# A change to a kernel

A Trainium2 kernel in Tile. Each change is traced through the code before it is run; then its result is given, and at the end why.

## The reference

~~~python
import numpy as np
import jax
import jax.numpy as jnp
def _softmax(x, axis=-1):
    return jax.nn.softmax(x, axis=axis)
def _gelu(x):
    return jax.nn.gelu(x, approximate=True)
def _silu(x):
    return jax.nn.silu(x)
def _sigmoid(x):
    return jax.nn.sigmoid(x)
def _layernorm(x, axis=-1, eps=1e-05):
    m = jnp.mean(x, axis=axis, keepdims=True)
    v = jnp.var(x, axis=axis, keepdims=True)
    return (x - m) / jnp.sqrt(v + eps)
def _scatter_add(tgt, idx, src, axis=0):
    return tgt.at[idx].add(src)
def _segment_sum(src, seg, n):
    return jax.ops.segment_sum(src, seg, n)
kernel_name = 'mk_gnn_preln_d1_gnn_r8_06bf6d'
def setup_inputs(seed: int=0):
    np.random.seed(seed)
    _w = jnp.asarray
    def _rec_inputs():
        import jax
        import jax.numpy as jnp
        _gk = jax.random.key(seed)
        x = -0.0003713 + 1 * jax.random.normal(jax.random.fold_in(_gk, 1), (12500, 256), jnp.float32)
        _s = jax.random.randint(jax.random.fold_in(_gk, 2), (100000,), 0, 12500, jnp.int32)
        _d = jax.random.randint(jax.random.fold_in(_gk, 3), (100000,), 0, 12500, jnp.int32)
        _loop = jnp.arange(12500, dtype=jnp.int32)
        src = jnp.concatenate([_s, _d, _loop])
        dst = jnp.concatenate([_d, _s, _loop])
        _o = jnp.argsort(dst, stable=True)
        src = src[_o]
        dst = dst[_o]
        edge_type_8 = jax.random.randint(jax.random.fold_in(_gk, 12), (212500,), 0, 8, jnp.int32)
        return (x, src, dst, edge_type_8)
    x, src, dst, edge_type_8 = _rec_inputs()
    def _L0_gnn_setup():
        import jax, jax.numpy as jnp
        import numpy as np
        N_NODES = 6250
        N_EDGES = 100000
        IN_FEAT = 256
        OUT_FEAT = 256
        NUM_RELS = 8
        ALPHA = 0.5
        key = jax.random.key(seed)
        k1, k2, k3, k4, k5, k6 = jax.random.split(key, 6)
        x = jax.random.normal(k1, (N_NODES, IN_FEAT), dtype=jnp.float32)
        edge_index = jax.random.randint(k2, (2, N_EDGES), 0, N_NODES, dtype=jnp.int64)
        edge_type = jax.random.randint(k3, (N_EDGES,), 0, NUM_RELS, dtype=jnp.int64)
        gain = float(np.sqrt(2.0))
        lim_w = gain * float(np.sqrt(6.0 / (IN_FEAT + OUT_FEAT)))
        weight = jax.random.uniform(k4, (NUM_RELS, IN_FEAT, OUT_FEAT), dtype=jnp.float32, minval=-lim_w, maxval=lim_w)
        loop_weight = jax.random.uniform(k5, (IN_FEAT, OUT_FEAT), dtype=jnp.float32, minval=-lim_w, maxval=lim_w)
        h_bias = jnp.zeros((OUT_FEAT,), dtype=jnp.float32)
        return {'edge_index': edge_index, 'x': x, 'edge_type': edge_type, 'weight': weight, 'h_bias': h_bias, 'loop_weight': loop_weight}
    _L0_gnn_all = _L0_gnn_setup()
    _L0_gnn_in = {k: v for k, v in _L0_gnn_all.items() if k in ('weight', 'h_bias', 'loop_weight')}
    del _L0_gnn_all
    return {'x': x, 'src': src, 'dst': dst, 'edge_type_8': edge_type_8, 'L0_gnn_weight': _L0_gnn_in['weight'], 'L0_gnn_h_bias': _L0_gnn_in['h_bias'], 'L0_gnn_loop_weight': _L0_gnn_in['loop_weight']}
def reference(x, src, dst, edge_type_8, L0_gnn_weight, L0_gnn_h_bias, L0_gnn_loop_weight):
    import jax
    import jax.numpy as jnp
    def _L0_gnn_ref(edge_index, x, edge_type, weight, h_bias, loop_weight):
        import jax, jax.numpy as jnp
        import numpy as np
        N_NODES = 6250
        N_EDGES = 100000
        IN_FEAT = 256
        OUT_FEAT = 256
        NUM_RELS = 8
        ALPHA = 0.5
        num_nodes = x.shape[0]
        src, dst = (edge_index[0], edge_index[1])
        hx = jnp.einsum('ni,rio->rno', x, weight)
        msg = hx[edge_type, src]
        agg = jax.ops.segment_sum(msg, dst, num_segments=num_nodes)
        node_repr = agg * jnp.asarray(ALPHA, x.dtype) ** 0.5
        node_repr = node_repr + h_bias
        loop_message = x @ loop_weight
        node_repr = node_repr + loop_message * jnp.asarray(1.0 - ALPHA, x.dtype) ** 0.5
        return node_repr
    edge_index = jnp.stack([src, dst])
    h = jnp.maximum(_layernorm(x, axis=-1), 0.0)
    x = x + _L0_gnn_ref(edge_index, h, edge_type_8, L0_gnn_weight, L0_gnn_h_bias, L0_gnn_loop_weight)
    return x
_drawn_inputs = setup_inputs
def setup_inputs(seed=0):
    import zlib
    import numpy as np
    out = dict(_drawn_inputs(seed))
    spreads = {'L0_gnn_h_bias': (0.0, 0.31)}
    factors = {}
    for name, (base, spread) in spreads.items():
        noise = np.random.default_rng([zlib.crc32(name.encode()), seed]).standard_normal(out[name].shape)
        drawn = base * np.exp(spread * noise) if base else spread * noise
        out[name] = jnp.asarray(drawn.astype(out[name].dtype))
    for name, factor in factors.items():
        out[name] = (out[name] * factor).astype(out[name].dtype)
    return out
~~~

## The kernel

This version passes the check below. Parts that the changes do not touch are left out, as marked.

~~~python
import dataclasses
from contextlib import ExitStack
import concourse.bass as bass
import concourse.tile as tile
from concourse import mybir
from concourse.masks import make_identity, make_lower_triangular
from concourse._compat import with_exitstack
F32 = mybir.dt.float32
BF16 = mybir.dt.bfloat16
U8 = mybir.dt.uint8
I32 = mybir.dt.int32
AF = mybir.ActivationFunctionType
ALU = mybir.AluOpType
AX = mybir.AxisListType
PSUM = bass.MemoryType.PSUM
DRAM = bass.MemoryType.DRAM
SYNC_DEP = mybir.DependencyInfo(mybir.DependencyClass.Sync, mybir.DependencyReason.DATA)
DVE = mybir.EngineType.DVE
SP = mybir.EngineType.SP
ACT = mybir.EngineType.Activation
P = 128
EPS = 1e-5
ALPHA = 0.5
XG = 4
EDGES = 271
TURN = 16
RAW = 80
SPAN = TURN * EDGES
BEFORE = 6
WIDE = 312
SHIFT = 6
LASTS = 22
PLACES = 32
TURNS = 256
NEAR = 8
WIN = 22
TAPER = 2
REACH = ((0, 13), (5, 17))
GROUP = 128
SLOTS = 6
CLEARED = 3
RING = GROUP * SLOTS
MSGS = 66
AHEAD = 64
STARTED = 24
STEEP = 2
NARROW = 170
# ... lines 48 to 54 stand in the diff
HOLD = 8
FAR = 40
STORE = 44
COUNTERS = 4
LANDINGS = 68
QUAD = 4
LEAD = 4
PAIR = 2
LAG = 1
BANKS = 4
DELAY = 6
REST = 3
SOON = 8
BATCH = 4
SHARED = 3
ROWS = 6
STAGED = 10
FIRST = 4
LATE = -4
PREP = 232
LOADED = 20
EARLY = 30
HELD = 30
SETTLE = 4
ROOM = 5
SHARE = 1.15
OVERDUE = 24
REGS = 16
class Plan:
    def __init__(self, N, E):
        U = PAIR * P
        first = RAW * U
        self.NU = NU = -(-E // U) if E <= first else RAW + -(-(E - first) // EDGES)
        self.EU = E - (NU - 1) * U if E <= first else E - first - (NU - RAW - 1) * EDGES
        self.NB = NB = 1 + -(-max(0, NU - RAW) // P)
        self.NT = NU * PAIR - (1 if self.EU <= P else 0)
        self.rate = N / E * EDGES
        s = 6.5 * (E / 4) ** 0.5 + EDGES
        lines = [(U, 0), (EDGES, first - RAW * EDGES)]
        last = (1.05 * EDGES, 1.05 * (first - RAW * EDGES) - 0.05 * E - 0.8 * EDGES + s)
        self.low = [(a * N / E, (b - s) * N / E) for a, b in [*lines, last]]
        self.high = [(a * N / E, (b + s) * N / E) for a, b in lines]
        rest = N % GROUP if N > GROUP else 0
        self.skew = GROUP - rest if rest else 0
        self.starts = [0, *range(rest, N, GROUP)] if rest else list(range(0, N, GROUP))
        self.ends = self.starts[1:] + [N]
        self.NG = len(self.starts)
        self.last = [
            min([NU - 1, *(int((e + 2 - b) / a) + 1 for a, b in self.low)]) for e in self.ends]
        self.last[-1] = NU - 1
        self.first = [
            max(0, min(int((s - WIN - 2 - b) / a) for a, b in self.high) - 1) if s else 0
            for s in self.starts]
        self.blocks = [
            [k for k in range(1, NB)
             if max(a * (RAW + P * (k - 1)) + b for a, b in self.low) <= e + NEAR
             and max(a * min(NU - 1, RAW + P * k - 1) + b for a, b in self.high) + WIN + LASTS + 2 >= s]
            for s, e in zip(self.starts[::XG], self.starts[XG::XG] + [N])]
        self.typed = min([q for q, b in enumerate(self.blocks) if b], default=len(self.blocks))
        assert XG * self.typed >= SLOTS
def general_path(tc, x, src, dst, etype, bias, out, h32, w, wl, ident):
    nc = tc.nc
    N, D = x.shape
    E = src.shape[0]
    KC = D // P
    R = w.shape[2] // D
    with tc.tile_pool(name="gd", bufs=1, space=DRAM) as gd, \
            tc.tile_pool(name="gc", bufs=1) as gc, \
            tc.tile_pool(name="gs", bufs=1) as gs, \
            tc.tile_pool(name="gp", bufs=1, space=PSUM) as gp:
        hx = gd.tile([N * R, D], F32, name="hx")
        acc = gd.tile([N + P, D], F32, name="gacc")
        before = gc.tile([P, P], F32, name="before")
        make_lower_triangular(nc, before, val=1.0, diag=False)
        spare = gc.tile([P, 1], F32, name="spare")
        nc.gpsimd.iota(spare, pattern=[[0, 1]], base=N, channel_multiplier=1,
                       allow_small_or_imprecise_dtypes=True)
        bias_bc = gc.tile([P, D], F32, name="bias_bc")
        nc.sync.dma_start(
            bias_bc, bass.AP(tensor=bias.tensor, offset=bias.offset, ap=[[0, P], [1, D]]))
        def at(a, start, n):
            return a[start : start + n] if isinstance(start, int) else a[bass.ds(start, n)]
# ... lines 137 to 162 left out
        def edges(e0, n):
# ... lines 164 to 184 left out
            of = gs.tile([P, 1], I32, name="g_of")
            nc.vector.scalar_tensor_tensor(
                of[:n], c["s"][:n], float(R), c["t"][:n], op0=ALU.mult, op1=ALU.add)
            m = gs.tile([P, D], F32, name="g_m")
            nc.gpsimd.indirect_dma_start(
                out=m[:n], out_offset=None, in_=hx[:, :],
                in_offset=bass.IndirectOffsetOnAxis(ap=of[:n, 0:1], axis=0))
            ps = gp.tile([P, D], F32, name="g_ps")
            nc.tensor.matmul(ps[:n], same[:n, :n], m[:n], start=True, stop=True)
            ss = gs.tile([P, D], F32, name="g_ss")
            nc.vector.tensor_copy(ss[:n], ps[:n])
            nc.gpsimd.indirect_dma_start(
                out=acc[:, :], out_offset=bass.IndirectOffsetOnAxis(ap=to[:n, 0:1], axis=0),
                in_=ss[:n], in_offset=None, compute_op=ALU.add)
# ... lines 199 to 206 left out
def kernel_body(
    ctx: ExitStack,
    tc: tile.TileContext,
    x: bass.AP,
    src: bass.AP,
    dst: bass.AP,
    etype: bass.AP,
    weight: bass.AP,
    bias: bass.AP,
    loop_weight: bass.AP,
    out: bass.AP,
):
    nc = tc.nc
    N, D = x.shape
    E = src.shape[0]
    R = weight.shape[0]
    KC = D // P
    C = R * WIN
    narrow = R * max(n for _, n in REACH)
# ... lines 226 to 228 left out
    NT = plan.NT
    U = PAIR * P
    NU = plan.NU
    EU = plan.EU
    NB = plan.NB
# ... lines 234 to 247 left out
    low = const.tile([P, NB], F32, name="low")
    high = const.tile([P, NB], F32, name="high")
    counts = const.tile([P, NB], F32, name="counts")
# ... lines 251 to 263 left out
    NARROWED = max(0, (row_of(NU - 1)[1] + 1 - TAPER) // PAIR * PAIR)
    def reach_of(t):
        b, half, row = place_of(t)
        return REACH[half] if b < NB - 1 or NB > 1 and row < NARROWED else (0, WIN)
    def place_of(t):
        u, i = divmod(t, PAIR)
        half = 0 if PAIR * u + 1 == NT else PAIR - 1 - i
        b, row = row_of(u)
        return b, half, row
    with ExitStack() as main:
# ... lines 274 to 279 left out
        small = main.enter_context(tc.tile_pool(name="small", bufs=4))
        msgs = main.enter_context(tc.tile_pool(name="msgs", bufs=MSGS // PAIR))
        ohs = main.enter_context(tc.tile_pool(name="ohs", bufs=2 + LEAD // QUAD))
        early = main.enter_context(tc.tile_pool(name="early", bufs=1))
        marks = main.enter_context(tc.tile_pool(name="marks", bufs=1))
# ... lines 285 to 287 left out
        banks = [ps_e.tile([P, 512], F32, name=f"ps{i}") for i in range(BANKS)]
# ... lines 289 to 297 left out
        msg, oh, offsets, kind = {}, {}, {}, {}
# ... lines 299 to 319 left out
        def load_indices(b):
            nat = {name: ep.tile([P, WIDE + 1], I32, name=f"nat_{name}") for name in "std"}
            if b == 0:
                for name, a in (("s", src), ("d", dst), ("t", etype)):
                    nc.sync.dma_start(nat[name][:, :U], bass.AP(
                        tensor=a.tensor, offset=a.offset, ap=[[U, P], [1, U]]))
                return nat
            rows_ = min(P, NU - RAW - (b - 1) * P)
            first = RAW * U + (b - 1) * P * EDGES
            begins = [first + r * EDGES - BEFORE for r in range(rows_)]
            full = sum(e + WIDE + 1 <= E for e in begins)
            spans = [first + k * SPAN for k in range(-(-rows_ // TURN))]
            nat["spans"] = small.tile([P, 2], I32, name="spans")
            if b == NB - 1:
# ... lines 334 to 337 left out
            for name, a, more in (("s", src, 0), ("d", dst, 1), ("t", etype, 0)):
                if full:
                    nc.sync.dma_start(nat[name][:full, : WIDE + more], bass.AP(
# ... lines 341 to 348 left out
            for k, e in enumerate(spans):
                n = min(TURN, rows_ - k * TURN)
                both = 2 if e + SPAN < E else 1
                queue.dma_start(nat["spans"][k * TURN : k * TURN + n, :both], bass.AP(
                    tensor=dst.tensor, offset=dst.offset + e, ap=[[0, n], [SPAN, both]]))
            return nat
        def turned(got, cols, to):
            def turn():
                for i in range(PAIR):
                    half = slice(i * P, (i + 1) * P)
                    in_run("turns", nc.tensor.transpose(
                        pt[:, half], got[cols][:, half], ident), i == PAIR - 1)
# ... lines 361 to 382 left out
        def sources(b, got):
# ... lines 384 to 391 left out
            def spans():
# ... lines 393 to 397 left out
                nc.vector.tensor_scalar(
                    got["kept"], got["kept"], most, limit if b == NB - 1 else float(U),
# ... lines 400 to 467 left out
                at = small.tile([P, LASTS], I32, name="at")
# ... lines 469 to 477 left out
        def columns(b, got):
            halves = [(slice(i * P, (i + 1) * P), o, n)
                      for i, (o, n) in enumerate(REACH if b < NB - 1 or b else ((0, WIN), (0, WIN)))]
            tapered = b == NB - 1 and b > 0
            def bases():
                if b == 0:
                    got["first"] = got["d"][:, 0:1]
                else:
# ... lines 486 to 488 left out
                    got["first"] = small.tile([P, 1], F32, name="first")
                    nc.vector.tensor_tensor(got["first"], up, got["from_"], op=ALU.add)
                got["base"] = small.tile([P, 1], F32, name="base")
                nc.vector.tensor_scalar(
                    got["base"], got["first"], low[:, b : b + 1], high[:, b : b + 1],
# ... lines 494 to 498 left out
            def plain_from():
                work_tile(got, "there", 1)
                for h, o, _ in halves:
# ... lines 502 to 512 left out
            def plain_final():
                for h, o, _ in halves:
# ... lines 515 to 521 left out
            def offs():
# ... lines 523 to 525 left out
                for i, (_, o, _) in enumerate(halves):
# ... lines 527 to 530 left out
            def fits():
# ... lines 532 to 536 left out
                nc.vector.tensor_tensor(far[:, 0:1], got["first"], got["base"], op=ALU.subtract)
# ... lines 538 to 541 left out
                for i, least, greatest in (
                        (0, 0, WIN), (1, -NEAR, WIN), (2, 0, WIDE - U), (3, 0, WIDE - U)):
# ... lines 544 to 550 left out
            def moved():
                work_tile(got, "col", 2)
                for i, (h, _, _) in enumerate(halves):
# ... lines 554 to 556 left out
            def to():
                for i, (h, _, n) in enumerate(halves):
# ... lines 559 to 617 left out
        def shared(first, then, ready=lambda: True, wait=0):
            if done["tile"] is None:
                first()
                for _, f in then:
                    f()
                return
            jobs.append((first, list(then), ready, done["tile"] + wait, done["step"]))
        def advance(t):
            if active:
                at, f, _ = active[0]
# ... lines 628 to 635 left out
            for k, (first, then, ready, at, of_step) in enumerate(jobs):
                if ready() and (t is None or max(at, done["free"]) <= t):
                    jobs.pop(k)
                    first()
# ... lines 640 to 649 left out
        def prepare(b):
            got = {}
            return [
                lambda: got.update(load_indices(b)), *sources(b, got), *last_edges(b, got),
                *columns(b, got), *places(b, got), *(verdict(got) if b == NB - 1 else [])]
# ... lines 655 to 658 left out
            if (N - d) // P < XG and (N - d) % P:
                pieces.append((d + k * P, 1, N - d - k * P))
        def rows_of(a, i):
            d, k, n = pieces[i]
            return a[d : d + k * n].rearrange("(k p) d -> p k d", p=n)
        bunch = []
        def moments(rows_, n, then, begun=None):
            if not bunch:
                bunch.append(small.tile([P, 2 * BATCH, 6], F32, name="stats") if begun is None else begun)
                if n < P:
                    nc.vector.memset(bunch[0], 0.0)
            stats = bunch[0]
            here = rows_ if begun is None else rows_[:-SHARED]
            for row in rows_:
                k = sum(len(r) for r, _, _ in bunch[1:])
                if begun is None or len(bunch) - 1 < len(here):
                    in_run("stats", nc.vector.bn_stats(stats[:n, k, :], row), row is here[-1])
                bunch.append(([row], n, None))
            bunch.append(([], n, then))
        def moments_by_scalar(stats, rows_, first):
            n = len(rows_)
            slots = stats[:, first : first + n, :]
            nc.vector.memset(slots, 0.0)
            for k, row in enumerate(rows_):
                nc.scalar.activation(
                    unused, row, AF.Identity, scale=1.0 / D, accum_out=slots[:, k, 1:2])
            for k, row in enumerate(rows_):
                nc.scalar.activation(
                    unused, row, AF.Square, bias=slots[:, k, 1:2], scale=-1.0,
                    accum_out=slots[:, k, 2:3])
            nc.scalar.copy(slots[:, :, 4], slots[:, :, 1])
        def close():
            if not bunch:
                return []
            stats, parts = bunch[0], bunch[1:]
            bunch.clear()
            rows_ = [(row, n) for r, n, _ in parts for row in r]
            k = len(rows_)
            halves = stats[:, :k, :].rearrange("p k (h c) -> p k h c", h=2)
            both = small.tile([P, 2 * BATCH, 3], F32, name="both")
            nc.vector.tensor_tensor(both[:, :k, :], halves[:, :, 0, :], halves[:, :, 1, :], op=ALU.add)
            spread = small.tile([P, 2 * BATCH], F32, name="spread")
            nc.vector.tensor_tensor(
                spread[:, :k], halves[:, :, 0, 1], halves[:, :, 1, 1], op=ALU.subtract)
            nc.vector.scalar_tensor_tensor(
                spread[:, :k], spread[:, :k], D / 4.0, spread[:, :k], op0=ALU.mult, op1=ALU.mult)
            nc.vector.tensor_tensor(spread[:, :k], spread[:, :k], both[:, :k, 2], op=ALU.add)
            rstd = small.tile([P, 2 * BATCH], F32, name="rstd")
            nc.scalar.activation(rstd[:, :k], spread[:, :k], AF.Sqrt, bias=eps, scale=1.0 / (D * scale**2))
            shift = small.tile([P, 2 * BATCH], F32, name="shift")
            def after():
                nc.vector.reciprocal(rstd[:, :k], rstd[:, :k])
                nc.vector.scalar_tensor_tensor(
                    shift[:, :k], both[:, :k, 1], -0.5, rstd[:, :k], op0=ALU.mult, op1=ALU.mult)
                for j, (row, n) in enumerate(rows_):
                    nc.scalar.activation(
                        row, row, AF.Relu, bias=shift[:n, j : j + 1], scale=rstd[:n, j : j + 1])
                for _, _, then in parts:
                    if then is not None:
                        then()
            return [after]
        xts = {}
        def load_rows(i):
            if i < len(pieces):
                _, k, n = pieces[i]
                j = i % STAGED - ROWS
                if j < 0:
                    xts[i] = rowp.tile([P, XG, D], F32, tag="rows", name="xt")
                else:
                    xts[i] = w.rearrange("p c (a k d) -> p (c a) k d", k=XG, d=D)[:, j, :, :]
                nc.sync.dma_start(xts[i][:n, :k, :], rows_of(x, i))
        def norm_rows(i):
            d, k, n = pieces[i]
            xt = xts.pop(i)
            def rest():
                nc.sync.dma_start(rows_of(h32, i), xt[:n, :k, :])
                if i > 1:
                    load_rows(i + STAGED - 2)
            moments([xt[:n, j, :] for j in range(k)], n, rest)
        def room(t):
            both = msgs.tile([P, PAIR, D], F32, name="msg")
# ... lines 740 to 746 stand in the diff
                room(t - t % PAIR)
            fetched[t] = len(fetched)
            for k, r in enumerate(range(0, P, SOURCES)):
                engine = SP if k in BY_SP else ACT
                fetches[engine].append((
                    done["tile"] + HOLD,
                    lambda r=r, engine=engine: load_sources(t, r, engine)))
        def gather(t):
            if t % PAIR == 0 and t not in msg:
                room(t)
            if t % QUAD:
                kind[t] = kind[t - 1]
            else:
                kind[t] = "h" if state["h32"] is not None and t >= state["h32"] + LATE else "x"
            table = {"h": h32, "x": x}[kind[t]]
            b, i, u = place_of(t)
            if single_rows(t) and t not in fetched and t - done["tile"] >= FAR:
                begin_fetch(t)
            if t in fetched:
                return
            at = i * P + u
            of = direct[:, i : i + 1] if t < PAIR else gidx[b][:, at : at + 1]
            i = nc.gpsimd.indirect_dma_start(
                out=msg[t], out_offset=None, in_=table[:, :],
                in_offset=bass.IndirectOffsetOnAxis(ap=of, axis=0))
            if kind[t] == "h":
                n = landed[t] = len(landed)
                i.then_inc(landings[n % LANDINGS], 16)
                tc.no_tile_sem_insts.add(i.ins.name)
                tc.add_to_no_dep_group(f"landed{t}", i.ins)
            if "unit" in latest:
                tc.add_manual_dep(
                    i.ins, latest["unit"], SYNC_DEP, reason="no faster than the sums")
        def goal(t):
            lead = max(NEXT, AHEAD - max(0, t - NARROW) // SLOPE)
            lead = min(lead, max(CLOSE, (NT - t) // SLOPE))
            return min(t + lead + 1, STARTED + STEEP * (t // PAIR * PAIR))
        def load_sources(t, r0, engine):
            b, _, u = place_of(t)
            _, vals = nc.values_load_multi_w_load_instructions(
                single[b][u : u + 1, r0 : r0 + SOURCES], engines=[engine],
                min_val=0, max_val=(N - 1) * D * 4,
                skip_runtime_bounds_check_because="clamped to the table where they are computed")
            queue = {SP: nc.sync, ACT: nc.scalar}[engine]
            k = fetched[t]
            def fetch_row(i, v):
                j = queue.dma_start(
                    msg[t][r0 + i : r0 + i + 1, :].bitcast(U8), h32_bytes[:, bass.ds(v, D * 4)])
                j.then_inc(counters[k % COUNTERS], 16)
                tc.no_tile_sem_insts.add(j.ins.name)
                tc.add_to_no_dep_group(f"rows{t}", j.ins)
                if i == 0 and k >= COUNTERS:
                    tc.add_manual_dep(
                        j.ins, summed[k - COUNTERS], SYNC_DEP, reason="counter is at rest")
            for i, v in reversed(list(enumerate(vals))):
                fetches[engine].insert(0, (0, lambda i=i, v=v: fetch_row(i, v)))
        def fetch(n):
            for list_ in fetches.values():
                for _ in range(n):
                    if list_ and list_[0][0] <= done["tile"]:
                        list_.pop(0)[1]()
        def onehots(t):
            n = min(QUAD, NT - t)
            o = ohs.tile([P, QUAD // PAIR, PAIR, C], F32, tag="oh", name="oh")
            b, _, u = place_of(t)
            width = R * max(sum(reach_of(t + i)[1:]) for i in range(n))
            k = 0
            for v, i in ((n // PAIR, PAIR), (1, n % PAIR)):
                if v and i:
                    of = col[b].rearrange("p (i u) -> p u i", i=PAIR)[:, u + k : u + k + v, :i]
                    j = nc.vector.tensor_tensor(
                        o[:, k : k + v, :i, :width],
                        iota_f[:, :width].unsqueeze(1).unsqueeze(1).to_broadcast([P, v, i, width]),
                        of.unsqueeze(3).to_broadcast([P, v, i, width]), op=ALU.is_equal)
                    k += v
            for i in range(n):
                oh[t + i] = o[:, i // PAIR, place_of(t + i)[1], :]
                made[t + i] = j.ins.name
        def load_offsets(u0):
            n = min(REGS, NU - u0)
            b, q = row_of(u0)
            _, vals = nc.values_load_multi_w_load_instructions(
                place[b][0:1, q : q + n], engines=[DVE], min_val=0, max_val=RING - 1,
                skip_runtime_bounds_check_because="clamped to the ring where it is computed")
            for i, v in enumerate(vals):
                offsets[u0 + i] = v
        def edge_sums(t):
            m, o = msg.pop(t), oh.pop(t)
            if t % PAIR == 0:
                bank = banks[t // PAIR % BANKS]
                sums["ps"] = bank[:, : KC * R * WIN].rearrange("p (c k) -> p c k", c=KC)
            ps = sums["ps"]
            i = t % PAIR
            b, half, _ = place_of(t)
            first, width = (R * n for n in reach_of(t))
            end = t == NT - 1 or i == PAIR - 1
            free = added.get(t // PAIR - BANKS)
            if i == 0 and free is not None and latest["pe"] is not None:
                tc.add_manual_dep(latest["pe"], free.name, SYNC_DEP, reason="bank is free")
            if i == 0 and latest["pe"] is not None:
                tc.add_manual_dep(latest["pe"], made[t], SYNC_DEP, reason="one-hots are made")
            if t in fetched:
                k = fetched[t]
                j = nc.tensor.wait_ge(counters[k % COUNTERS], 16 * P * (k // COUNTERS + 1))
                tc.declare_fence(j.ins, group=f"rows{t}")
            for c in range(KC):
                j = nc.tensor.matmul(
                    ps[:, c, first : first + width], m[:, c * P : (c + 1) * P], o[:, :width],
                    start=(i == 0 and c == 0), stop=(end and c == KC - 1), skip_group_check=True)
                if t in landed and c == 0:
                    n = landed[t]
                    j.wait_op(landings[n % LANDINGS], 16 * (n // LANDINGS + 1), "sem-ge")
                    tc.declare_no_dep(
                        j.ins, group=f"landed{t}", reason="waits for the landing by count")
                    tc.declare_fence(j.ins, group=f"landed{t}")
                else:
                    in_run("sums", j, end and c == KC - 1)
            latest["pe"] = j.ins
            if end:
                latest["unit"] = j.ins.name
            if t in fetched:
                summed[fetched[t]] = j.ins.name
            return ps
        sums = {}
        latest, made = {"pe": None}, {}
        order = RING + WIN
        def add_sums(u, ps):
            empty = []
            for g in range(1, plan.NG):
                if plan.first[g] == u:
                    while plan.first[g] and (g, "slot") not in zeroed:
                        advance(None)
                    empty += [zeroed.pop(k) for k in [k for k in zeroed if k[0] == g]]
            a = acc[:, :, :, bass.ds(offsets.pop(u), WIN)]
            a = dataclasses.replace(a, dep_tracking_offset=order)
            ps = ps.rearrange("p c (d r) -> p c r d", r=R)
            i = nc.vector.tensor_tensor(a, a, ps, op=ALU.add)
            added[u] = i.ins
            for j in empty:
                tc.add_manual_dep(i.ins, j.name, SYNC_DEP, reason="columns are empty")
        def slot(g):
            return (plan.starts[g] + plan.skew) % RING, plan.ends[g] - plan.starts[g]
        def clear(g):
            s0, n = slot(g)
            a = acc[:, :, :, s0 : s0 + n].rearrange("p c r d -> p (c r) d")
            i = nc.scalar.activation(a, zero.unsqueeze(2).to_broadcast([P, KC * R, n]), AF.Copy)
            zeroed[g, "slot"] = i.ins
        def turn_nodes(g, pool):
            n = plan.ends[g] - plan.starts[g]
            pst = pt[:, : KC * P].rearrange("p (c d) -> p c d", c=KC)
            def turn():
                rows_ = got["h", g // XG][:, g % XG, :]
                for c in range(KC):
                    in_run("turns", nc.tensor.transpose(
                        pst[:, c, :n], rows_[:n, c * P : (c + 1) * P], ident[:n, :n]), c == KC - 1)
            def keep():
                got["self", g] = pool.tile([P, KC, GROUP], F32, name="self_t")
                nc.vector.tensor_copy(got["self", g][:, :, :n], pst[:, :, :n])
            return turn, keep, pst
        def begin(g):
            s0, n = slot(g)
            q = g // XG
            o = plan.starts[g] - plan.starts[XG * q]
            turn, keep, pst = turn_nodes(g, selves)
            def own(r):
                of = typed[q][:, o : o + n].unsqueeze(1).to_broadcast([P, KC, n])
                i = nc.vector.scalar_tensor_tensor(
                    acc[:, :, r, s0 : s0 + n], of, float(r + 1), pst[:, :, :n],
                    op0=ALU.is_equal, op1=ALU.mult)
                in_run("own", i, r == R - 1)
                if r == R - 1:
                    zeroed[g, "slot"] = i.ins
            def write():
                for r in range(R):
                    writes.append((g, 0.42, lambda r=r: own(r)))
            shared(turn, [(2, write), (2, keep)], lambda: q in typed)
        def mark(q):
            while any(b not in listed for b in plan.blocks[q]):
                step()
            marked[q] = []
            for k, b in enumerate(plan.blocks[q]):
                m = marks.tile([P, 2, XG * GROUP], BF16, tag=f"mark{k}", name="mark")
                for i, edge in enumerate((firsts[b], stops[b])):
                    in_run("marks", nc.vector.tensor_scalar(
                        m[:, i, :], line, edge, float(-plan.starts[XG * q]),
                        op0=ALU.subtract, op1=ALU.is_ge), b == plan.blocks[q][-1] and i == 1)
                marked[q].append((b, m))
        def find_types(q):
            def find():
                parts = [(b, m, i) for b, m in marked.pop(q) for i in range(2)]
                for b, m, i in parts:
# ... lines 938 to 941 left out
            def kinds_of():
                of = marks.tile([P, 2, XG * GROUP], BF16, tag="mark0", name="of")
                nc.vector.tensor_tensor(
                    of[:LASTS, 0, :].rearrange("p (h n) -> p h n", n=TURNS),
# ... lines 946 to 948 left out
                nc.vector.tensor_tensor(
                    of[:LASTS, 1, :], of[:LASTS, 0, :], pt[:LASTS, :], op=ALU.mult)
                marked[q] = of[:LASTS, 1, :]
# ... lines 952 to 961 left out
        def load_groups(name, table, q):
# ... lines 963 to 967 left out
            for g in groups[:short]:
                n = plan.ends[g] - plan.starts[g]
                nc.sync.dma_start(rows_[:n, g % XG, :], table[plan.starts[g] : plan.ends[g]])
            if groups[short:]:
                nc.sync.dma_start(
                    rows_[:, short : len(groups), :],
                    table[plan.starts[groups[short]] : plan.ends[groups[-1]]].rearrange(
                        "(k p) d -> p k d", p=P))
        def group_ahead(g):
# ... lines 977 to 984 left out
            if q < plan.typed:
                def turned_nodes():
                    turn, keep, _ = turn_nodes(g, early)
# ... lines 988 to 999 left out
        def group_work(g):
# ... lines 1001 to 1030 left out
            def finish():
# ... lines 1032 to 1037 left out
                if final is not None and g != final and done["tile"] >= NT - HELD:
                    alone = rows_[:n, k, :]
                    stores.append((NT, lambda: nc.sync.dma_start(out[d0 : d0 + n], alone)))
                elif XG * (q + 2) >= plan.NG or n < P:
                    nc.sync.dma_start(out[d0 : d0 + n], rows_[:n, k, :])
                elif k == XG - 1:
                    first = plan.starts[XG * q + shorts(q)]
                    to, of = out[first : d0 + n].rearrange("(k p) d -> p k d", p=P), rows_[:, shorts(q) :, :]
                    stores.append((done["tile"] + STORE, lambda: nc.sync.dma_start(to, of)))
# ... lines 1047 to 1071 left out
        with tc.manual_schedule():
# ... lines 1073 to 1082 left out
            tid = small.tile([P, NB], I32, name="tid")
            nc.gpsimd.iota(tid[:, 0:1], pattern=[[0, 1]], base=0, channel_multiplier=1)
            nc.gpsimd.iota(tid[:, 1:], pattern=[[P, NB - 1]], base=RAW, channel_multiplier=1)
# ... lines 1086 to 1096 left out
            for t in range(PAIR, min(STARTED, NT)):
                gather(t)
            gathered = min(STARTED, NT)
            for bound, lines in ((low, plan.low), (high, plan.high)):
                whole = small.tile([P, NB], I32, name="whole")
                f = small.tile([P, NB], F32, name="bound_f")
                nc.vector.tensor_scalar(f, tid, *lines[0], op0=ALU.mult, op1=ALU.add)
                for a, b in lines[1:]:
                    other = small.tile([P, NB], F32, name="bound_o")
# ... lines 1106 to 1119 left out
            nc.vector.tensor_scalar(
                limit, tid[:, 0:1], float(row_of(NU - 1)[1]), float(-P if NT % PAIR else 0),
# ... lines 1122 to 1146 left out
            def load_weights():
                bias_in = got["bias"] = rowp.tile([P, XG, D], F32, tag="rows", name="biasr")[:, 0, :]
                nc.sync.dma_start(
                    bias_in, bass.AP(tensor=bias.tensor, offset=bias.offset, ap=[[0, P], [1, D]]))
# ... lines 1151 to 1168 left out
            def blocks_ahead(t):
                for b in range(1, NB):
# ... lines 1171 to 1178 left out
            def batch(t, n=BATCH):
                done["scaled"] = t + n
                ts = raw(t, n)
                if ts:
                    moments([msg[i] for i in ts], P, None, begun.pop(t, None))
                return close()
            def begin_batch(t):
                ts = raw(t, 2 * BATCH)
                if len(ts) == 2 * BATCH and not begun:
                    begun[t] = small.tile([P, 2 * BATCH, 6], F32, name="stats")
                    moments_by_scalar(begun[t], [msg[i] for i in ts[-SHARED:]], len(ts) - SHARED)
            queue = []
            def issue(t):
                budget = total = 0.0
                for _, until, c, _ in queue:
                    total += c
                    budget = max(budget, total / max(1, until - t) + 1e-9)
                while queue and (budget > 0 and t >= queue[0][0] or t >= queue[0][1]):
                    _, _, c, f = queue.pop(0)
# ... lines 1198 to 1209 left out
            for t in range(0, min(NT, LEAD + 1), QUAD):
                onehots(t)
            for t in range(NT):
# ... lines 1213 to 1215 left out
                while gathered < min(NT, goal(t)):
                    gather(gathered)
                    gathered += 1
                while t < NT - HELD and stores and stores[0][0] <= t:
# ... lines 1220 to 1232 left out
                elif done["norm"] < len(pieces):
                    for i in range(1 if NT > 400 else 20):
                        if done["norm"] < len(pieces):
                            norm_rows(done["norm"])
                            done["norm"] += 1
                            if t % BATCH % 2 or NT <= 400 or done["norm"] == len(pieces):
                                after += close()
                    if NT <= 400:
# ... lines 1241 to 1248 left out
                if t % QUAD == 2 and t + LEAD + QUAD - 2 < NT:
                    onehots(t + LEAD + QUAD - 2)
                    credit -= 0.89
                if t % (PAIR * REGS) == 0 and t // PAIR + REGS < NU:
                    load_offsets(t // PAIR + REGS)
                ps = edge_sums(t)
# ... lines 1255 to 1258 left out
                while writes and credit > 0:
                    _, cost, f = writes.pop(0)
# ... lines 1261 to 1270 left out
                if t < NT - SOON * PAIR:
                    issue(t)
                if t % PAIR == PAIR - 1 or t == NT - 1:
                    waiting.append((t // PAIR, ps))
                while waiting and (len(waiting) > LAG or t >= NT - SOON * PAIR):
                    u, ps = waiting.pop(0)
                    add_sums(u, ps)
                    while (next_group < plan.NG and plan.last[next_group] <= u
                           and (done["weights"] or (NT <= 400 and done["norm"] == len(pieces)))):
                        g = next_group
                        while background and NT <= 400:
                            step()
                        until = PAIR * (plan.first[g + SLOTS] - 3) - REST if g + SLOTS < plan.NG else NT - 1
                        ready = t + max(0, min(DELAY, NT - 1 - t - 2 * DELAY))
# ... lines 1285 to 1298 left out
                if t >= NT - SOON * PAIR:
# ... lines 1300 to 1335 left out
~~~

## The check

Each version is built for the chip and then run in the instruction-level simulator with its race detector on. The run must end, and the outputs must be finite and agree with the reference within bounds. A version can fail by a data race, a semaphore race, a deadlock, NaN or inf, wrong values, a read of memory that it has not written, or a refusal by the build. The simulator fills memory that was never written with NaN and refuses most reads of bytes that still belong to an earlier tile. Tile gives a tile its slot at its first write; tiles of one tag take their slots in the order in which the code first writes them, while other ready work may be reordered; a deadlock over slots is found when the kernel is built.

## Change 1, to the kernel above

~~~diff
--- before.py
+++ after.py
@@ -48,7 +48,7 @@
 SLOPE = 5
 NEXT = 24
 CLOSE = 8
-SINGLE = 26
+SINGLE = 25
 FETCH = 4
 SOURCES = 32
 BY_SP = (0, 2)
@@ -740,7 +740,7 @@
             for i in range(PAIR):
                 msg[t + i] = both[:, i, :]
         def single_rows(t):
-            return (t % SINGLE == SINGLE - 1 and t + 2 * NEAR < NT
+            return (t % SINGLE == 6 and t + 2 * NEAR < NT
                     and state["h32"] is not None and t // QUAD * QUAD >= state["h32"] + LATE + AHEAD)
         def begin_fetch(t):
             if t not in msg:
~~~

### Trace

1. Hunk 1: `SINGLE` goes 26 to 25. Hunk 2: `single_rows` now takes `t % SINGLE == 6` instead of `== SINGLE - 1`. Together they alter which tiles are fetched row by row from `h32` on SP and ACT. Places touched: `fetched`, `counters`, `summed`, `landed`, `msg[t]`, and the reads of `single[b]`. No shape, pool or bank changes.

2. Sizes. E = 212500, U = 256, first = 80 * 256 = 20480. NU = 80 + ceil(192020 / 271) = 80 + 709 = 789, so NT is about 1578 and `t + 2 * NEAR < NT` holds nearly to the end. Old choices: 25, 51, 77, 103, ..., all odd because 26 is even. New choices: 6, 31, 56, 81, ..., 206, 231, 256, 281, ..., alternating even and odd. Only those at least 60 past `state["h32"]` count; where that state is set is left out.

3. Is `msg` room handled for even t? `gather(256)` calls `room(256)` if 256 is absent, then `begin_fetch(256)` finds it present. If begun earlier, `room(t - t % PAIR)` is `room(256)` and `gather(257)` finds its half. No duplicate room appears.

4. Can the four counters clash with spacing 25? Tile k and k + 4 are 100 tiles apart. The lead of `goal` is at most 64 plus one, and the rows wait another `HOLD` = 8. So `summed[k - COUNTERS]` exists when fetch k begins, and the dependency on it orders the increment after the old wait. The wait value `16 * P * (k // COUNTERS + 1)` is 2048 for k = 0..3 and 4096 for k = 4; 128 rows times 16 is 2048 per use. This closes.

5. Landings. `landed` counts only indirect gathers, numbered in gather order. At most about 66 tiles are ahead and 68 semaphores exist; each gather also depends on `latest["unit"]`. More frequent row fetches only lower the number of landings in flight. This closes too.

6. PE order for an even fetched tile. At i = 0, `latest["pe"]`, the previous matmul, takes the waits on `free` and `made[t]`, then `wait_ge` on the counter stands before the matmuls. `start` is on c = 0 at i = 0 and is still given, so the bank's bits are cleared as usual. Both matmuls of t enter `in_run` with end false; t + 1 has its own landing wait at c = 0 and ends the run at c = 1. Any mixture is consistent with how the x tiles run all through `in_run`, whose body is left out.

7. First write of the pair. For even t the neighbour's gather writes `msg[t + 1]` on GpSimd and the rows fill `msg[t]`; before, the neighbour was t - 1. The two halves are disjoint bytes, so no new overlap arises.

8. Which sources does a row fetch use? `place_of(t)` gives `half = PAIR - 1 - i`: odd t has half 0, even t has half 1. The indirect gather honours this: `at = i * P + u`, column `gidx[b][:, at : at + 1]`. `load_sources` does not: `b, _, u = place_of(t)`, then `single[b][u : u + 1, r0 : r0 + SOURCES]`, with r0 in 0, 32, 64, 96.

9. By hand: t = 256 gives u = 128, i = 0, half 1; RAW is 80, so it is row 48 of block 1. t = 257 gives the same block, same row, half 0. Both would read columns 0..127 of row 48 of `single[1]`. The old code only ever asked for odd t, so those columns must hold half 0's source offsets for the passing kernel. The writer of `single` is left out, but no layout can make one slice serve two different halves.

10. Is the one-hot half matched? `onehots` stores `o[:, i // PAIR, place_of(t + i)[1], :]`, half 1 for t = 256, and `edge_sums` uses `reach_of` with half 1. So rows of half 0's source nodes are multiplied by half 1's destinations and types. Offsets are within `0..(N - 1) * D * 4`, memory is written, waits are met: the result is finite.

11. Extent. Roughly thirty even tiles are hit over 1578, each with 128 edges: some thousands of edges add the features of an unrelated node. A node has about 17 edges and the weights are not small, so whole output rows move far beyond rounding.

12. Forecast: no ordering or slot fault is visible; half 1 tiles fetched with half 0 sources is certain on every schedule. Wrong values are expected.

Verdict before the run: it gives wrong values (chance of passing: 4 in 100).

### Result

The version gave wrong values.

~~~text
output 0 (12500, 256): relative error 1.141e-01 (under 2e-2 is asked for); farthest at (9565, 127): 11.513749122619629 for -3.3756511211395264
~~~

## Trying a fix

Steps 8 and 9 found it: even tiles fetch half 0's sources from `single[b]`. That explains relative error 1.141e-01 and row 9565's 11.51 against -3.38. The `== 6` test with odd `SINGLE` admits them. `single`'s writer is unprinted, so choosing the pair's odd tile is safest.

~~~diff
--- before.py
+++ after.py
@@ -741,5 +741,5 @@
                 msg[t + i] = both[:, i, :]
         def single_rows(t):
-            return (t % SINGLE == 6 and t + 2 * NEAR < NT
+            return (t % PAIR == PAIR - 1 and 6 in (t % SINGLE, (t - 1) % SINGLE) and t + 2 * NEAR < NT
                     and state["h32"] is not None and t // QUAD * QUAD >= state["h32"] + LATE + AHEAD)
         def begin_fetch(t):
~~~

Tiles 256 and 306 give way to 257 and 307, while 231 and 281 stay. Every fetched tile is then half 0, and the mean spacing stays 25. Gaps alternate between 24 and 26, so a counter returns after 100 tiles, beyond the lead of about 73. Rows and order move slightly; an unprinted use of `SINGLE` is the remaining risk. A pass is likely. Chance of passing: 90 in 100.

The patched version passed the check.

The pass confirms that the wrong values go once every row-fetched tile is odd, though the patched version was not run on a chip. This cures the fault: the addresses fetched change, and no wait is added. It gives up the bare `== 6` choice, since each even pick moves to its odd neighbour. The try's lead of about 73 is too high: `goal` lets `gather` run at most 64 tiles ahead, and `HOLD` delays the rows, which brings their tile nearer instead of farther; 100 tiles is beyond that all the more. `load_sources` still drops the half, so it is the other place to mend, and whether `single` holds half 1 stays unseen.

## Why change 1 failed

One slice of source offsets cannot serve both halves of a unit, so a path that drops the half from `place_of(t)` is right for one half only. The rule comes from the code, where the indirect gather and `onehots` both use the half. Before the change, an even `SINGLE` with residue `SINGLE - 1` made every choice odd, which protected these lines. A chip would be harmed too, since it would follow the same addresses (not run).

The trace in hindsight. The forecast of wrong values was right, and steps 8 and 9 decided it. The recount holds: the last unit has 152 edges, more than `P`, so NT is exactly 1578. Step 11's "roughly thirty" holds: even choices that can qualify run from 156 to 1556, which is 29. `gather` itself begins a row fetch only at least `FAR` = 40 tiles ahead, and the lead of `goal` later falls to 24, so the later choices count only if a left-out line calls `begin_fetch`. Steps 2, 6 and 9 lean on left-out lines: where that state is set, the body of `in_run`, and the writer of `single`. The first run reported only wrong values, and the patched version passed with a counter again returning after 100 tiles. Both fit steps 4 to 7, which found no ordering fault, but do not prove them for every schedule.

To carry over. When a change alters which tile indices take a special path, check the parity or residue of the old and new choices against every index component which that path discards, here the half returned by `place_of`.
